# Per-span neighbour-count summing widened from two stored sets to four, with the schedule's credits, piece slots and PSUM sums resized to match

A Trainium2 kernel in raw Bass, reviewed for correctness before it was run.

## The reference

~~~python
import numpy as np
import jax
import jax.numpy as jnp
def _softmax(x, axis=-1):
    return jax.nn.softmax(x, axis=axis)
def _gelu(x):
    return jax.nn.gelu(x, approximate=True)
def _silu(x):
    return jax.nn.silu(x)
def _sigmoid(x):
    return jax.nn.sigmoid(x)
def _layernorm(x, axis=-1, eps=1e-05):
    m = jnp.mean(x, axis=axis, keepdims=True)
    v = jnp.var(x, axis=axis, keepdims=True)
    return (x - m) / jnp.sqrt(v + eps)
def _scatter_add(tgt, idx, src, axis=0):
    return tgt.at[idx].add(src)
def _segment_sum(src, seg, n):
    return jax.ops.segment_sum(src, seg, n)
kernel_name = 'mk_gnn_resnorm_d2_gnn_r8_2f79fb'
def setup_inputs(seed: int=0):
    np.random.seed(seed)
    _w = jnp.asarray
    def _rec_inputs():
        import jax
        import jax.numpy as jnp
        _gk = jax.random.key(seed)
        x = -0.0001006 + 1 * jax.random.normal(jax.random.fold_in(_gk, 1), (6250, 96), jnp.float32)
        _s = jax.random.randint(jax.random.fold_in(_gk, 2), (50000,), 0, 6250, jnp.int32)
        _d = jax.random.randint(jax.random.fold_in(_gk, 3), (50000,), 0, 6250, jnp.int32)
        _loop = jnp.arange(6250, dtype=jnp.int32)
        src = jnp.concatenate([_s, _d, _loop])
        dst = jnp.concatenate([_d, _s, _loop])
        _o = jnp.argsort(dst, stable=True)
        src = src[_o]
        dst = dst[_o]
        edge_attr_96 = -4.21973e-06 + 0.0999841 * jax.random.normal(jax.random.fold_in(_gk, 12), (106250, 96), jnp.float32)
        return (x, src, dst, edge_attr_96)
    x, src, dst, edge_attr_96 = _rec_inputs()
    def _L0_gnn_setup():
        import jax, jax.numpy as jnp
        import numpy as np
        N_NODES = 6250
        N_EDGES = 100000
        HID = 96
        def _gelu(x):
            return jax.nn.gelu(x, approximate=False)
        key = jax.random.key(seed)
        ks = jax.random.split(key, 12)
        s = 1.0 / np.sqrt(HID)
        return {'x_feat': jax.random.normal(ks[0], (N_NODES, HID), jnp.float32), 'bases': jax.random.normal(ks[1], (N_EDGES, HID), jnp.float32) * 0.1, 'W_pre': jax.random.normal(ks[2], (HID, HID), jnp.float32) * s, 'b_pre': jax.random.normal(ks[3], (HID,), jnp.float32) * s, 'W1': jax.random.normal(ks[4], (HID, HID), jnp.float32) * s, 'b1': jax.random.normal(ks[5], (HID,), jnp.float32) * s, 'W2': jax.random.normal(ks[6], (HID, HID), jnp.float32) * s, 'b2': jax.random.normal(ks[7], (HID,), jnp.float32) * s, 'src': jax.random.randint(ks[8], (N_EDGES,), 0, N_NODES, jnp.int32), 'dst': jax.random.randint(ks[9], (N_EDGES,), 0, N_NODES, jnp.int32)}
    _L0_gnn_all = _L0_gnn_setup()
    _L0_gnn_in = {k: v for k, v in _L0_gnn_all.items() if k in ('W_pre', 'b_pre', 'W1', 'b1', 'W2', 'b2')}
    del _L0_gnn_all
    def _L1_gnn_setup():
        import jax, jax.numpy as jnp
        import numpy as np
        N_NODES = 6250
        N_EDGES = 100000
        D_IN = 96
        D_OUT = 96
        key = jax.random.key(seed)
        k1, k2, k3, k4, k5, k6 = jax.random.split(key, 6)
        x = jax.random.normal(k1, (N_NODES, D_IN), dtype=jnp.float32)
        edge_index = jax.random.randint(k2, (2, N_EDGES), 0, N_NODES, dtype=jnp.int32)
        W_lin = jax.random.normal(k3, (D_OUT, D_IN), dtype=jnp.float32) * 0.1
        b_lin = jax.random.normal(k4, (D_OUT,), dtype=jnp.float32) * 0.1
        W_root = jax.random.normal(k5, (D_OUT, D_IN), dtype=jnp.float32) * 0.1
        b_root = jax.random.normal(k6, (D_OUT,), dtype=jnp.float32) * 0.1
        return {'x': x, 'edge_index': edge_index, 'W_lin': W_lin, 'b_lin': b_lin, 'W_root': W_root, 'b_root': b_root}
    _L1_gnn_all = _L1_gnn_setup()
    _L1_gnn_in = {k: v for k, v in _L1_gnn_all.items() if k in ('W_lin', 'b_lin', 'W_root', 'b_root')}
    del _L1_gnn_all
    return {'x': x, 'src': src, 'dst': dst, 'edge_attr_96': edge_attr_96, 'L0_gnn_W_pre': _L0_gnn_in['W_pre'], 'L0_gnn_b_pre': _L0_gnn_in['b_pre'], 'L0_gnn_W1': _L0_gnn_in['W1'], 'L0_gnn_b1': _L0_gnn_in['b1'], 'L0_gnn_W2': _L0_gnn_in['W2'], 'L0_gnn_b2': _L0_gnn_in['b2'], 'L1_gnn_W_lin': _L1_gnn_in['W_lin'], 'L1_gnn_b_lin': _L1_gnn_in['b_lin'], 'L1_gnn_W_root': _L1_gnn_in['W_root'], 'L1_gnn_b_root': _L1_gnn_in['b_root']}
def reference(x, src, dst, edge_attr_96, L0_gnn_W_pre, L0_gnn_b_pre, L0_gnn_W1, L0_gnn_b1, L0_gnn_W2, L0_gnn_b2, L1_gnn_W_lin, L1_gnn_b_lin, L1_gnn_W_root, L1_gnn_b_root):
    import jax
    import jax.numpy as jnp
    def _L0_gnn_ref(x_feat, bases, W_pre, b_pre, W1, b1, W2, b2, src, dst):
        import jax, jax.numpy as jnp
        import numpy as np
        N_NODES = 6250
        N_EDGES = 100000
        HID = 96
        def _gelu(x):
            return jax.nn.gelu(x, approximate=False)
        n = x_feat.shape[0]
        h = _gelu(x_feat @ W_pre + b_pre)
        msg = h[src] * bases
        aggr = jax.ops.segment_sum(msg, dst, num_segments=n)
        x = x_feat + aggr
        y = _gelu(_gelu(x @ W1 + b1) @ W2 + b2)
        return x + y
    def _L1_gnn_ref(x, edge_index, W_lin, b_lin, W_root, b_root):
        import jax, jax.numpy as jnp
        import numpy as np
        N_NODES = 6250
        N_EDGES = 100000
        D_IN = 96
        D_OUT = 96
        src, dst = (edge_index[0], edge_index[1])
        n = x.shape[0]
        deg = jax.ops.segment_sum(jnp.ones(src.shape[0], dtype=x.dtype), dst, num_segments=n)
        dinv = jax.lax.rsqrt(jnp.maximum(deg, 1.0))
        norm = dinv[src] * dinv[dst]
        h = x @ W_lin.T + b_lin
        msgs = h[src] * norm[:, None]
        agg = jax.ops.segment_sum(msgs, dst, num_segments=n)
        out = agg + x @ W_root.T + b_root
        return jax.nn.relu(out)
    edge_index = jnp.stack([src, dst])
    x = _layernorm(x + _L0_gnn_ref(x, edge_attr_96, L0_gnn_W_pre, L0_gnn_b_pre, L0_gnn_W1, L0_gnn_b1, L0_gnn_W2, L0_gnn_b2, src, dst), axis=-1)
    x = _layernorm(x + _L1_gnn_ref(x, edge_index, L1_gnn_W_lin, L1_gnn_b_lin, L1_gnn_W_root, L1_gnn_b_root), axis=-1)
    return x
_drawn_inputs = setup_inputs
def setup_inputs(seed=0):
    import zlib
    import numpy as np
    out = dict(_drawn_inputs(seed))
    spreads = {}
    factors = {'L0_gnn_b_pre': 3.805}
    for name, (base, spread) in spreads.items():
        noise = np.random.default_rng([zlib.crc32(name.encode()), seed]).standard_normal(out[name].shape)
        drawn = base * np.exp(spread * noise) if base else spread * noise
        out[name] = jnp.asarray(drawn.astype(out[name].dtype))
    for name, factor in factors.items():
        out[name] = (out[name] * factor).astype(out[name].dtype)
    return out
~~~

## The kernel before

This version passed the check below.

Parts that the change does not touch are left out, as marked.

~~~python
from contextlib import ExitStack
import concourse.bass as bass
from concourse import mybir
F32 = mybir.dt.float32
BF16 = mybir.dt.bfloat16
I32 = mybir.dt.int32
ALU = mybir.AluOpType
ACT = mybir.ActivationFunctionType
AX = mybir.AxisListType
P = 128
N_NODES, D = 6250, 96
N_EDGES = 106250
EPS = 1e-5
UT = 5
GU = 3
BODY_TILES = N_EDGES // P
REM = N_EDGES - BODY_TILES * P
UNITS = BODY_TILES // UT
TAILS = [P] * (BODY_TILES - UNITS * UT) + [REM]
ALL_UNITS = UNITS + 1
COLS = BODY_TILES + 1
WIDE = 52
GROUPS = WIDE + UNITS - WIDE * GU
GT = GU * UT
WIDE_COLS = WIDE * GT
LAST_COL = (UNITS - 1) * UT
WIN = 128
NARROW = 64
WINDOWS = -(-N_NODES // WIN)
GS, ES, MS = 8, 4, 5
EARLY = 5
EARLY_TILES = EARLY * UT
ROWS_AT = 12
CT = 4
CN = CT * P
NT = -(-N_NODES // P)
NP = NT * P
REST = N_NODES - (NT - 1) * P
WHOLE = tuple(range(0, NT, CT)) + (NT,)
FINE = (0,) + tuple(range(3, NT - 5, CT)) + (NT - 4, NT - 2, NT)
CHUNKS = len(WHOLE) - 1
CUTS = len(FINE) - 1
BATCHES = -(-EARLY_TILES // CT)
XT_AT = (0, 1, 4, 8, CHUNKS)
PHASES = (16, 8)
RATE, RATE_LAST = 1.25, (1.5, 2, 3, 3, 5, 8)
TWO_FROM = 8
LATER = 2
ZS = 5
BY_VECTOR = 2
WD = 5
NW = N_NODES // WD
PAIRS = NW // 2
PK = -(-PAIRS // P)
WK = 2 * PK
KC = NT * WD
BP = 4
BUILDS = -(-PAIRS // BP)
GW = 25
GD = GW * WD
STORES = N_NODES // GD
DN = 2 * GD
SPANS = N_NODES // DN
PS = 8
SPLIT = 12
UPPER = N_NODES - SPLIT * DN
FLAG_AT = 1
BUILD_AT = 3
BUILD_STEP = 0.65
CREDIT = (11.0, 14.0)
LEAST = ((124, 8), (ALL_UNITS - 12, 4), (ALL_UNITS, 2))
SETS = (0, 5, 10, 15, 20, 25, 30, 35, 40, 45, 48, 50)
FINALS = len(SETS) - 1
ROWS = (slice(0, GD // 16 * 16), slice(GD // 16 * 16, GD))
EAGER = 5
EAGER_SPANS = SETS[EAGER] // 2
LOADED = (0, 1, 2, 3, 7, 4, 5, 6)
LOAD_AT, LOAD_STEP = 116, 4
assert REM > 0 and UT * D <= 512 and EARLY <= GS and NW * WD == N_NODES
assert NT % CT == 1 and len(TAILS) == 1 and SETS[-1] == STORES and STORES % 2 == 0 and STORES * GD == N_NODES
assert CUTS - 1 == next(c for c in range(CUTS) if FINE[c] == NT - 2) and FINE[CUTS - 2] == NT - 4
def needed(c):
    part = min(FINE[c + 1] * P, N_NODES) / N_NODES
    edges = N_EDGES * part + 4.4 * (N_EDGES * part * (1 - part)) ** 0.5 + 20
    units = min(-(-int(edges) // (P * UT)), UNITS)
    return GROUPS if c == CUTS - 1 else group_of(units - 1) + 1
def group_of(u):
    return min(u // GU if u < WIDE * GU else WIDE + u - WIDE * GU, GROUPS - 1)
def reach(g):
    return WIN if g < WIDE else NARROW
def first_unit(g):
    return g * GU if g < WIDE else WIDE * GU + g - WIDE
def last_unit(g):
    return UNITS if g == GROUPS - 1 else first_unit(g + 1) - 1
def sizes(u):
    return [P] * UT if u < UNITS else TAILS
def tiles_of_cut(c):
    return FINE[c + 1] - FINE[c]
def last_pair_of(k):
    return (k * GW + GW - 1) // 2
def span_end(e):
    return DN * e + DN
def span_chunk(e):
    return next(c for c in range(CUTS) if FINE[c + 1] * P >= span_end(e))
def phases_of(c):
    return [p for p in range(PHASES[0]) if c < TWO_FROM or p not in (3, 14, 15)]
def schedule():
    order, pieces, runs = [], [], []
    added = [min(last_unit(g) + LATER, ALL_UNITS) for g in range(GROUPS)]
    steps = {u: [] for u in range(ALL_UNITS)}
    at = 0
    for c in range(CUTS - 1):
        at = max(at, added[needed(c) - 1] + 1)
        rate = RATE if c < CUTS - 7 else RATE_LAST[c - (CUTS - 7)]
        phases = phases_of(c)
        for i, p in enumerate(phases):
            steps[min(at + int(i / rate), UNITS)].append((p, c))
        at = at + int((len(phases) - 1) / rate) + 1
    known, summed, apart = 0, [0] * SPANS, [None] * SPANS
    stored = [ALL_UNITS] * STORES
    built = BUILD_AT + int((BUILDS - 1) * BUILD_STEP)
    open_run, waiting, credit = [], [], 0.0
    def upto(e):
        return min(known, CUTS - 2 if e < EAGER_SPANS else CUTS - 1)
    def begin(e):
        to = upto(e)
        is_apart = span_chunk(e) >= known
        takes = None if is_apart else apart[e]
        apart[e] = len(runs) if is_apart else None
        runs.append([e, None, is_apart, takes])
        return [(e, c, len(runs) - 1, c == summed[e], c == to - 1) for c in range(summed[e], to)]
    def emit_piece(u):
        e, c, r, first, last = open_run.pop(0)
        order.append(("piece", len(pieces)))
        pieces.append((e, c, r, first, last))
        runs[r][1] = len(pieces) - 1
        summed[e] = c + 1
        if last:
            waiting.append((u, r))
    def pick(u, least):
        best, most = None, least - 1
        for e in range(SPANS):
            ready = span_chunk(e) < known or e >= SPLIT
            if ready and stored[2 * e + 1] + 4 <= u:
                gain = FINE[upto(e)] - FINE[summed[e]]
                if gain > most:
                    best, most = e, gain
        return best
    def flush(u):
        while waiting and waiting[0][0] < u:
            order.append(("dense", waiting.pop(0)[1]))
    def next_piece(u, least):
        if not open_run:
            e = pick(u, least)
            if e is not None:
                while len(waiting) > 2:
                    order.append(("dense", waiting.pop(0)[1]))
                open_run.extend(begin(e))
        if open_run:
            emit_piece(min(u, UNITS))
    order += [("meta", 0), ("edges", 0)]
    for u in range(ALL_UNITS):
# ... lines 163 to 170 left out
        flush(u)
        order += [("store", k) for k in range(STORES) if stored[k] == u]
        if u >= LOAD_AT and (u - LOAD_AT) % LOAD_STEP == 0 and (u - LOAD_AT) // LOAD_STEP < len(LOADED):
            order.append(("load", LOADED[(u - LOAD_AT) // LOAD_STEP]))
        credit += CREDIT[u > built]
        pairs = []
        for j in range(BUILDS):
            if BUILD_AT + int(j * BUILD_STEP) == u:
                order.append(("build", j))
                pairs += range(j * BP, min(j * BP + BP, PAIRS))
        slots = max(len(pairs), 2 * CT)
        for i in range(slots):
            for k, (p, c) in enumerate(steps[u]):
                if k * slots // len(steps[u]) == i:
                    order.append(("step0", p, c))
                    if p == phases_of(c)[-1]:
                        known = c + 1
            if i == 2 and 0 < u < UNITS:
                order.append(("edges", u + 1))
            if i < len(pairs):
                order.append(("pair", pairs[i]))
                for k in range(STORES):
                    if last_pair_of(k) == pairs[i]:
                        stored[k] = u + 1
            if credit >= CT:
                was = len(pieces)
                if open_run or not (waiting and u <= built + 1):
                    next_piece(u, next(n for until, n in LEAST if u < until))
                if len(pieces) > was:
                    credit -= tiles_of_cut(pieces[-1][1])
                else:
                    credit = min(credit, 2.0 * CT)
    order += [("add", g) for g in range(GROUPS) if added[g] == ALL_UNITS]
    order += [("load", c) for c in range(FINALS) if c not in LOADED]
    while open_run or pick(2 * ALL_UNITS, 1) is not None:
        next_piece(2 * ALL_UNITS, 1)
    flush(2 * ALL_UNITS)
    def step1(c, *ps):
        order.extend(("step1", p, c) for p in ps)
    behind = {0: ((0, 0), (0, 1)), 1: ((0, 2),), 5: ((0, 3), (0, 4), (1, 0), (1, 1)), 12: ((1, 2),)}
    for p in phases_of(CUTS - 1):
        order.append(("step0", p, CUTS - 1))
        order.extend(("step1",) + step for step in behind.get(p, ()))
    done = [x[2] for x in order if x[0:2] == ("step1", 1)]
    for c in range(FINALS + 1):
        if c < FINALS:
            if c >= EAGER:
                step1(c, 0)
            elif c not in done:
                step1(c, 1)
            step1(c, 2, 3)
        if 1 <= c <= FINALS:
            step1(c - 1, 5, 6, 7)
        if c < FINALS:
            step1(c, 4)
    return order, pieces, runs, apart
def build(nc, x, xT_in, src, dst, first, tile_first, tile_rows, edge, edge_tail, W_pre, b_pre, W1, b1, W2, b2,
          WlinT, b_lin, WrootT, b_root, out):
    with ExitStack() as ctx:
        def sb(name, shape, dt=F32):
            return ctx.enter_context(nc.sbuf_tensor(name, shape, dt))
        def sem(name):
            return ctx.enter_context(nc.semaphore(name))
        def sems(name):
            return [sem(name + "_r0"), sem(name + "_r1")]
        table = [nc.dram_tensor("table_h", (NP, D), F32).ap(),
                 nc.dram_tensor("table_t", (NP, D), F32).ap()]
        x2_hbm = nc.dram_tensor("x2_hbm", (NP, D), F32).ap()
        counts_hbm = nc.dram_tensor("counts_hbm", (STORES, P, NT * GD), BF16).ap()
        early_late = sb("early_late", [P, NT * 3 * D // 2])
        xT = early_late[0:D + 1, 0:NP]
        parts = early_late[:].bitcast(BF16).rearrange("p (a q d) -> p a q d", q=3, d=D)
        counts_raw = sb("counts_raw", [P, 2 * NT * GD // 2])
        counts = counts_raw[:].bitcast(BF16).rearrange("p (s a n) -> p s a n", s=2, n=GD)
        below = counts_raw[:, 0:WK * COLS // 2].bitcast(BF16)
        firsts = counts_raw[:, WK * COLS // 2 + 5:WK * COLS // 2 + 5 + COLS].bitcast(I32)
        upper = sb("upper", [D, UPPER])
        wrow = counts_raw[:, 0:PK * 6 * P].bitcast(I32).rearrange("p (k q e) -> p k q e", q=6, e=P)
        piece_raw = sb("piece_raw", [P, PS * CT * DN // 2])
        piece = piece_raw[:].bitcast(BF16).rearrange("p (s h n) -> p s h n", s=PS, h=2)
        hots_raw = sb("hots_raw", [P, 2 * BP * (P + KC)])
        hots = hots_raw[:].bitcast(BF16).rearrange("p (s n) -> p s n", s=2)
        def hot_b(j):
            return hots[:, j % 2, 0:BP * P * 2].rearrange("p (i b w) -> p i b w", i=BP, w=2)
        def hot_k(j):
            return hots[:, j % 2, BP * P * 2:].rearrange("p (i k w) -> p i k w", i=BP, w=2)
        def scratch(raw, q, dt=F32):
            return raw[:, q * WK * P:(q + 1) * WK * P].bitcast(dt).rearrange("p (k e) -> p k e", e=P)
        sel, step_d, step_s = (scratch(piece_raw, q) for q in range(3))
        more_d, more_s, next_d, next_s = (scratch(hots_raw, q // 2)[:, q % 2 * PK:(q % 2 + 1) * PK] for q in range(4))
        is_next = counts_raw[:, PK * 6 * P:PK * 7 * P].rearrange("p (k e) -> p k e", e=P)
        src_i, blk_i = scratch(piece_raw, 0, I32), scratch(piece_raw, 2, I32)
        src_b, src_bf = scratch(hots_raw, 0, I32), scratch(hots_raw, 1)
        valid, key = scratch(piece_raw, 0), scratch(piece_raw, 2)
        sumT = sb("sumT", [D + 1, NP + WIN])
        kb = sb("kb", [P, 2 * WK * P], BF16)
        srcs = sb("srcs", [P, COLS], I32)
# ... lines 268 to 324 left out
        def bank(name, shape):
            return ctx.enter_context(nc.psum_tensor(name, shape, F32))
# ... lines 327 to 424 left out
        s_inv = sems("s_inv")
        order, pieces, runs, apart = schedule()
        def before(item, *of):
            return sum(1 for x in order[:order.index(item)] if x[0:len(of)] == of)
        def added_before(item):
            return before(item, "add")
        def rooted_before(item):
            return sum(1 for x in order[:order.index(item)] if x[0] == "step0" and x[1] == phases_of(x[2])[-1])
        last_pair = order.index(("pair", PAIRS - 1))
        one_bank = sum(1 for r in range(len(runs)) if any(
            x[2] == r and order.index(("piece", q)) < last_pair for q, x in enumerate(pieces)))
        def bank_of(r):
            return 1 if r < one_bank else (r - one_bank) % 2
        def sums(r):
            return bank_q[bank_of(r)]
        def run_before(r):
            return max((v for v in range(r) if bank_of(v) == bank_of(r)), default=None)
        def set_nodes(c):
            return slice(SETS[c] * GD, SETS[c + 1] * GD)
        def chunks_of(c):
            return sum(1 for f in range(CUTS) if FINE[f] * P < set_nodes(c).stop)
        def is_apart(k):
            return apart[k // 2] is not None
        def tiles_in(c, cuts=FINE):
            return cuts[c + 1] - cuts[c]
        def again_0(step):
            for c in range(CUTS):
                for p in phases_of(c):
                    step(p, CUTS + c, c)
        def again_1(step):
            for c in range(FINALS):
                for p in range(PHASES[1]):
                    step(p, FINALS + c, c)
        def out_before(n, c):
            each = 16 * len(ROWS)
# ... lines 460 to 462 left out
        def x_count(n):
            return 32 * (n + 1) + 16 * ((n + 1) // CUTS)
        def nodes_of(c, cuts=FINE):
            return slice(cuts[c] * P, cuts[c + 1] * P)
        def tiles_of(c, cuts=FINE):
            return slice(cuts[c], cuts[c + 1])
        def flat(a):
            return a.rearrange("p t d -> p (t d)")
        def rows_of(tab, c, cuts=FINE):
            return tab[nodes_of(c, cuts), :].rearrange("(t p) d -> p t d", p=P)
        def by_tile(bank, tiles, d=D):
# ... lines 474 to 515 left out
        def _(sp):
            sp.dma_start(w_pre[0:D, :], W_pre).then_inc(s_wpre, 16)
            for q in range(4):
                cols = slice(XT_AT[q] * CN, min(XT_AT[q + 1] * CN, N_NODES))
                sp.dma_start(xT[0:D, cols], xT_in[:, cols]).then_inc(s_xT[q], 16)
            sp.wait_ge(s_pad, 1)
            sp.dma_start(dsts[:, 0:COLS - 1], dst[0]).then_inc(s_dst, 16)
# ... lines 523 to 535 left out
            def load_x(n, c):
# ... lines 537 to 539 left out
                sp.dma_start(xc[:, 0:whole], x[FINE[c] * P:(FINE[c] + whole) * P, :].rearrange("(t p) d -> p t d", p=P)
                             ).then_inc(s_xc, 16)
                cols = min(tiles_in(c) * P, N_NODES - FINE[c] * P)
                sp.dma_start(xTc[0:D, 0:cols], xT_in[:, FINE[c] * P:FINE[c] * P + cols]).then_inc(s_xc, 16)
                if c == CUTS - 1:
                    sp.dma_start(xc[0:REST, whole], x[N_NODES - REST:N_NODES, :]).then_inc(s_xc, 16)
            for u in range(ES):
                load_edges(u)
            for c in range(CHUNKS):
                sp.wait_ge(s_h, c + 1)
                sp.dma_start(rows_of(table[0], c, WHOLE),
                             h_out[:, c % 4, 0:tiles_in(c, WHOLE) * D].rearrange("p (t d) -> p t d", d=D)
                             ).then_inc(s_tab[c % 4], 16)
            for dst_tile, src_ap in ((w1[:], W1), (b1c[:], b1),
                                     (w2[0:D, :], W2), (w2[D:D + 1, :], b2),
                                     (w_lin[0:D, :], WlinT), (w_lin[D:D + 1, :], b_lin),
                                     (w_root[0:D, :], WrootT), (w_root[D:D + 1, :], b_root)):
                sp.dma_start(dst_tile, src_ap).then_inc(s_w, 16)
            sp.wait_ge(s_init, 1)
            load_x(0, 0)
            def store_counts(k):
                sp.wait_ge(s_kept, last_pair_of(k) + 1)
                sp.dma_start(counts_hbm[k], counts[:, k % 2].rearrange("p a n -> p (a n)")
                             ).then_inc(s_store[k % 2], 16)
            def load_piece(q):
                e, c = pieces[q][:2]
                for s in range(2):
                    sp.wait_ge(s_store[s], 16 * (e + 1))
                if q >= PS:
                    sp.wait_ge(s_used, q - PS + 1)
                cols = slice(FINE[c] * GD, FINE[c + 1] * GD)
                sp.dma_start(piece[:, q % PS, :, 0:tiles_in(c) * GD],
                             counts_hbm[2 * e:2 * e + 2, :, cols].rearrange("h b n -> b h n")
                             ).then_inc(s_piece[q % PS], 16)
            def load_last(c):
                if c in (0, 1, 2, 3, 7):
                    for s in range(2):
                        sp.wait_ge(s_store[s], 16 * len(range(s, STORES, 2)))
                elif c in (4, 5, 6):
                    sp.wait_ge(s_pair, PAIRS)
                    for s in range(2):
                        sp.wait_ge(s_store[s], 16 * len(range(s, STORES, 2)))
                else:
                    sp.wait_ge(s_msg, ALL_UNITS)
                cols = slice(FINE[CUTS - 2 if c < EAGER else CUTS - 1] * GD, NT * GD)
                sp.dma_start(last_counts[c], counts_hbm[SETS[c]:SETS[c + 1], :, cols].rearrange("h b n -> b h n")
                             ).then_inc(s_load[c], 16)
            def load_back(n, c):
# ... lines 588 to 595 left out
            def step_0(p, n, c):
                tiles = tiles_in(c)
                if p == 0 and n >= CUTS:
                    load_x(n, c)
# ... lines 600 to 607 left out
            def step_1(p, n, c):
                if p == 0 and n >= FINALS:
                    load_back(n, c)
                if p == 3 and n < FINALS and c + GS < FINALS:
                    load_back(n + GS, c + GS)
                if p == 7:
                    sp.wait_ge(s_y, n + 1)
                    if by_vector(c):
                        sp.wait_ge(s_y_rest, of_its_kind(n, c) + 1)
                    rows = by_rows(out, c)
                    for part in ROWS:
                        sp.dma_start(rows[part], z[part, c % ZS, 0:tiles_in(c, SETS)]).then_inc(s_out[c % ZS], 16)
            stores_sent, loaded, ahead = 0, 0, PS
            for item in order:
                what = item[0]
                if what == "unit":
                    if item[1] + ES < ALL_UNITS:
                        sp.wait_ge(s_msg, item[1] + 1)
                        load_edges(item[1] + ES)
                elif what == "store":
                    store_counts(item[1])
                    stores_sent += 1
                elif what == "piece":
                    ahead = min(item[1] + PS, len(pieces))
                while loaded < ahead and 2 * pieces[loaded][0] + 2 <= stores_sent:
                    load_piece(loaded)
                    loaded += 1
                if what == "step0":
                    step_0(item[1], item[2], item[2])
                elif what == "load":
                    load_last(item[1])
                elif what == "back":
                    load_back(item[1], item[1])
                elif what == "step1":
                    step_1(item[1], item[2], item[2])
            flag_reg = left_flag(sp)
            with sp.If_ne(flag_reg, 0):
# ... lines 645 to 648 left out
                sp.wait_ge(s_lmsg, UNITS + 1)
                for j, k in enumerate(TAILS):
                    sp.dma_start(edg[0:k, 0, j, :], edge_tail[j * P:j * P + k, :]
                                 ).then_inc(s_ledge, 16)
# ... lines 653 to 659 left out
        def _(pool):
# ... lines 661 to 669 left out
            for t in range(EARLY_TILES):
# ... lines 671 to 677 left out
                pool.indirect_dma_start(
                    gath[:, t, :], None, x,
                    bass.IndirectOffsetOnAxis(ap=srcs[:, t:t + 1], axis=0)
                ).then_inc(s_xrows[t // CT], 16)
            pool.iota(win_start[:], [[WIN, WINDOWS]], base=0, channel_multiplier=0,
                      allow_small_or_imprecise_dtypes=True).then_inc(s_const, 1)
# ... lines 684 to 695 left out
            def mean_and_var(n, c):
# ... lines 697 to 706 left out
                pool.wait_ge(s_mean[1], k * 2 + 2)
                pool.tensor_scalar(q, q, D / 4.0, None, ALU.mult).then_inc(s_sum, 1)
                pool.tensor_tensor(m, even, odd, ALU.add)
                pool.wait_ge(s_sum, k + 1)
# ... lines 711 to 735 left out
        def _(act):
# ... lines 737 to 747 left out
            for b in range(BATCHES + 1):
                if b < BATCHES:
                    act.wait_ge(s_xrows_turned, b + 1)
                    cols = slice(0, len(batch(b)) * P)
                    act.copy((x2T, y1)[b % 2][0:D, cols], bank_a[0:D, cols]).then_inc(s_xrows_kept, 1)
                if b > 0:
                    c = CHUNKS + b - 1
# ... lines 755 to 765 left out
            def keep_pair(m):
# ... lines 767 to 769 left out
                if (i == 0 or k_last != k) and k_last >= 2:
                    act.wait_ge(s_store[k_last % 2], 16 * (k_last // 2))
                if k_last == k:
                    act.copy(counts[:, k % 2, :, i * WD:(i + 2) * WD].rearrange("p a (w n) -> p a w n", w=2), counted
# ... lines 774 to 842 left out
            with act.If_ne(flag_reg, 0):
                for r in range(2):
# ... lines 845 to 847 left out
                    act.wait_ge(s_ladd[r], UNITS * WINDOWS + 1)
                    act.copy(slot_idx[:, 0:len(TAILS)], srcs[:, UNITS * UT:COLS]).then_inc(s_lidx[r], 1)
                    (again_0, again_1)[r]((step_0, step_1)[r])
        def general_dve(dve, r, rows):
            if r == 0:
                dve.memset(sumT[:], 0.0).then_inc(s_cleared, 1)
                dve.wait_ge(s_cleared, 1)
                dve.wait_ge(s_const, 2)
                dve.sem_inc(s_lmsg, 1)
            dve.sem_inc(s_ladd[r], 1)
            def general_unit(g, ks):
# ... lines 859 to 861 left out
                if r == 0:
                    dve.wait_ge(s_lgath[0], g * (16 * UT) + 16 * tiles)
                    dve.wait_ge(s_ledge, g * 16 + 16 * (tiles if ks is TAILS else 1))
                    if ks is TAILS:
                        for j, rows_j in enumerate(ks):
# ... lines 867 to 872 left out
                with dve.Fori(0, WINDOWS) as w:
# ... lines 874 to 885 left out
                    dve.tensor_tensor(sumT[0:rows, bass.ds(w * WIN, WIN)],
                                      sumT[0:rows, bass.ds(w * WIN, WIN)],
                                      seg[0:rows, 0:WIN], ALU.add).then_inc(s_ladd[r], 1)
            with dve.Fori(0, UNITS) as g:
                general_unit(g, sizes(0))
            general_unit(UNITS, TAILS)
            dve.wait_ge(s_ladd[r], ALL_UNITS * WINDOWS + 1)
        def node_stage_0(dve, p, n, c):
# ... lines 894 to 903 left out
            if p == 4:
# ... lines 905 to 909 left out
                dve.tensor_scalar(degs[:, 0:tiles], turned[:, :, D], -1.0, 1.0, ALU.add, ALU.max)
                dve.tensor_tensor(rows, xc[:, 0:tiles], turned[:, :, 0:D], ALU.add).then_inc(s_zx, 1)
            if p == 7:
                dve.wait_ge(s_zx, n + 1)
                dve.wait_ge(s_y2, n + 1)
                dve.tensor_tensor(rows, rows, y2[:, 0:tiles], ALU.add).then_inc(s_z, 1)
                dve.wait_ge(s_z, n + 1)
                for t in range(tiles):
# ... lines 918 to 942 left out
            if p == 13:
# ... lines 944 to 950 left out
                dve.tensor_tensor(t, by_tile(bank_a, tiles), by_node, ALU.mult)
                dve.tensor_tensor(high, by_tile(bank_a, tiles), by_node, ALU.mult).then_inc(s_t, 1)
                dve.wait_ge(s_t, n + 1)
                dve.tensor_tensor(rest, t, high, ALU.subtract)
                dve.tensor_tensor(middle, t, high, ALU.subtract).then_inc(s_t1, 1)
                dve.wait_ge(s_t1, n + 1)
                dve.tensor_tensor(low, rest, middle, ALU.subtract).then_inc(s_parts, 1)
            if p == phases_of(c)[-1]:
                dve.wait_ge(s_rmm, n + 1)
                dve.wait_ge(s_x1, n + 1)
                if n < CUTS:
                    dve.wait_ge(s_add, added_before(("step0", p, c)))
                dve.tensor_copy(sumT[0:D, nodes_of(c)], second_bank(c)[0:D, 0:tiles * P]).then_inc(s_base, 1)
        def node_stage_1(dve, p, n, c):
            s, tiles = c % ZS, tiles_in(c, SETS)
# ... lines 966 to 1008 left out
        def _(dve):
            dve.memset(srcs[:, COLS - 1:COLS], 0)
            dve.memset(dsts[:, COLS - 1:COLS], N_NODES - 1)
            dve.memset(xT[:, N_NODES:NP], 0.0).then_inc(s_pad, 1)
            dve.wait_ge(s_pad, 1)
            for q in range(4):
                dve.memset(xT[D:D + 1, XT_AT[q] * CN:min(XT_AT[q + 1] * CN, NP)], 1.0).then_inc(s_ones, 1)
            dve.memset(msg[:, :, :, D:D + 1], 1.0)
            dve.memset(xTc[D:D + 1, :], 1.0)
# ... lines 1018 to 1036 left out
            for c in range(CUTS):
                if taken_at[c + 1] > taken_at[c]:
                    dve.memset(taken[:, taken_at[c]:taken_at[c + 1]], float(P * FINE[c]))
            dve.memset(sumT[:], 0.0).then_inc(s_zero, 1)
            dve.wait_ge(s_dst, 3 * 16)
            dve.memset(rel[:], 0.0).then_inc(s_rel, 1)
# ... lines 1043 to 1062 left out
            dve.tensor_scalar(extent[:, 7:8], extent[:, 6:7], float(WIN - NARROW), None, ALU.add)
            dve.tensor_scalar(extent[:, 4:5], extent[:, 1:2], -1.0, None, ALU.mult).then_inc(s_ext, 1)
            dve.wait_ge(s_ext, 2)
            dve.tensor_tensor(extent[:, 0:1], extent[:, 0:1], extent[:, 7:8], ALU.max).then_inc(s_ext, 1)
            dve.wait_ge(s_ext, 3)
            dve.tensor_scalar(extent[:, 3:4], extent[:, 0:1], -float(WIN - 1), None, ALU.add).then_inc(s_ext, 1)
            dve.wait_ge(s_zero, 1)
            dve.wait_ge(s_init, 1)
            def unit(u):
# ... lines 1072 to 1087 left out
                if u < EARLY:
                    dve.wait_ge(s_h, CHUNKS - (-(u + 1) * UT // CT))
                else:
                    dve.wait_ge(s_gath[u % GS], gathers_before(u))
# ... lines 1092 to 1113 left out
            def merge_windows():
# ... lines 1115 to 1145 left out
                dve.tensor_scalar(blk_i, src_i, 7, None, ALU.arith_shift_right)
                dve.tensor_scalar(src_b, src_i, P - 1, None, ALU.bitwise_and).then_inc(s_merge, 1)
                wait()
                dve.tensor_scalar(valid, step_d, float(WD), None, ALU.is_lt)
# ... lines 1150 to 1157 left out
            def judge():
# ... lines 1159 to 1166 left out
                dve.wait_ge(s_ext, 7)
                dve.tensor_scalar(flag[:], worst[:, 3:4], 0.0, None, ALU.is_gt).then_inc(s_flag, 1)
            def build_hots(j):
                n, w = pairs_in(j), j * BP * 2
                keys, blocks = (kb[:, q * WK * P + w:q * WK * P + w + 2 * n].rearrange("p (i w) -> p i w", w=2)
                                for q in range(2))
                if j == 0:
                    dve.wait_ge(s_kb, 5)
                if j >= 2:
                    dve.wait_ge(s_pair, (j - 1) * BP)
                dve.tensor_tensor(hot_b(j)[:, 0:n], iota_b.unsqueeze(1).to_broadcast([P, n, P, 2]),
                                  blocks.unsqueeze(2).to_broadcast([P, n, P, 2]), ALU.is_equal)
                dve.tensor_tensor(hot_k(j)[:, 0:n], iota_k.unsqueeze(1).to_broadcast([P, n, KC, 2]),
                                  keys.unsqueeze(2).to_broadcast([P, n, KC, 2]), ALU.is_equal).then_inc(s_hots, 1)
            def dense(r):
                e, q, is_apart, takes = runs[r]
                run_sum = sums(r)[0:D, 0:DN]
                high = upper[:, (e - SPLIT) * DN:(e - SPLIT) * DN + DN] if e >= SPLIT else None
                if is_apart:
                    total = high
                else:
                    total = sumT[0:D, e * DN:e * DN + DN]
                    dve.wait_ge(s_base, span_chunk(e) + 1)
                    dve.wait_ge(s_add, added_before(("dense", r)))
                if r > 0:
                    dve.wait_ge(s_dense, r)
                if takes is not None:
                    dve.tensor_tensor(total, total, high, ALU.add).then_inc(s_taken, 1)
                    dve.wait_ge(s_taken, sum(1 for v in runs[:r + 1] if v[3] is not None))
                dve.wait_ge(s_used, q + 1)
                if is_apart and not any(v[0] == e and v[2] for v in runs[:r]):
                    dve.tensor_copy(total, run_sum).then_inc(s_dense, 1)
                else:
                    dve.tensor_tensor(total, total, run_sum, ALU.add).then_inc(s_dense, 1)
            for item in order:
                what = item[0]
# ... lines 1203 to 1226 left out
        def _(pe):
# ... lines 1228 to 1307 left out
            def begin_run(r):
                if run_before(r) is not None:
                    hold(s_dense, run_before(r) + 1)
                elif bank_of(r) == 1:
                    hold(s_kb, 2)
                else:
                    hold(s_kept, PAIRS)
            def sum_piece(q):
                e, c, r, first, last = pieces[q]
                if first:
                    begin_run(r)
                hold_parts(c)
                pe.wait_ge(s_piece[q % PS], 16 * (q // PS + 1))
                for i in range(tiles_in(c)):
                    rows = piece[:, q % PS, :, i * GD:(i + 1) * GD]
                    for part in range(3):
                        mm = pe.matmul(sums(r)[0:D, 0:DN], parts[:, FINE[c] + i, part, :], rows,
                                       start=(first and i == 0 and part == 0),
                                       stop=(last and i == tiles_in(c) - 1 and part == 2))
                mm.then_inc(s_used, 1)
            def step_0(p, n, c):
                tiles = tiles_in(c)
                if p == 1:
                    if n > 0:
                        hold(s_t, n)
                        hold(s_base, n)
                    else:
                        hold(s_kb, 5)
                        hold(s_flag, 1)
# ... lines 1337 to 1366 left out
            def turn_set(n, c):
# ... lines 1368 to 1375 left out
                elif c >= 5:
                    hold(s_t, n // FINALS * CUTS + CUTS)
                    hold(s_base, n // FINALS * CUTS + CUTS)
                tiles = tiles_in(c, SETS)
                for t in range(tiles):
                    k = SETS[c] + t
                    last = pe.matmul(set_bank(c)[0:GD, t * (D + 1):(t + 1) * (D + 1)],
                                     sumT[:, k * GD:(k + 1) * GD], ident[0:D + 1, 0:D + 1], start=(t == 0),
                                     stop=(n >= FINALS and t == tiles - 1), is_transpose=True)
                    if n < FINALS and is_apart(k):
                        last = pe.matmul(set_bank(c)[0:GD, t * (D + 1):t * (D + 1) + D],
                                         upper[:, k * GD - SPLIT * DN:(k + 1) * GD - SPLIT * DN], ident[0:D, 0:D],
                                         start=False, stop=False)
                return last
            def add_counts(c, f):
                hold_parts(f)
                pe.wait_ge(s_load[c], 16)
                first = FINE[CUTS - 2 if c < EAGER else CUTS - 1]
                tiles = tiles_in(c, SETS)
                for t in reversed(range(tiles)):
                    if f < CUTS - 1 and (SETS[c] + t) // 2 >= EAGER_SPANS:
                        continue
                    for i in range(FINE[f], FINE[f + 1]):
                        for part in range(3):
                            last = pe.matmul(set_bank(c)[0:GD, t * (D + 1):t * (D + 1) + D],
                                             last_counts[c][:, t, (i - first) * GD:(i - first + 1) * GD],
                                             parts[:, i, part, :], start=False,
                                             stop=((f, t, i, part) == (CUTS - 1, 0, NT - 1, 2)))
                return last
            def step_1(p, n, c):
                if p == 0:
                    last = turn_set(n, c)
                    if n >= FINALS:
                        last.then_inc(s_aggn, 1)
                if p == 1 and n < FINALS:
                    add_counts(c, CUTS - 2)
                if p == 2 and n < FINALS:
                    add_counts(c, CUTS - 1).then_inc(s_aggn, 1)
            for item in order:
# ... lines 1415 to 1428 left out
            with pe.If_ne(flag_reg, 0):
                for r in range(2):
                    rows = (D + 1, D)[r]
                    def general_unit(g, ks, r=r, rows=rows):
                        tiles = len(ks)
                        with pe.Fori(0, WINDOWS) as w:
# ... lines 1435 to 1449 left out
def kernel(**inputs):
# ... lines 1451 to 1477 left out
    d = {k: nc.dram_tensor(f"in_{k}", v.shape, mybir.dt.from_np(v.dtype), kind="ExternalInput").ap()
         for k, v in arrays.items()}
    out = nc.dram_tensor("out_y", (N_NODES, D), F32, kind="ExternalOutput").ap()
# ... lines 1481 to 1487 left out
~~~

## The change

The second layer's aggregation multiplies bf16 count blocks by the three-part split of `t`, one span of nodes at a time. This version makes a span four stored sets (500 nodes) instead of two, so each stationary load of `parts` serves a 500-column matmul. The piece ring drops to four slots of double size, spans fall from 25 to 13 with a half-width last one, and costs, gains and credit limits are rescaled to keep the same work per unit. Waits, store counts and slices come from `span_sets(e)` and `span_nodes(e)`.

~~~diff
--- before.py
+++ after.py
@@ -58,12 +58,13 @@
 BUILDS = -(-PAIRS // BP)
 GW = 25
 GD = GW * WD
 STORES = N_NODES // GD
-DN = 2 * GD
-SPANS = N_NODES // DN
-PS = 8
-SPLIT = 12
+HALVES = 4
+DN = HALVES * GD
+SPANS = -(-STORES // HALVES)
+PS = 4
+SPLIT = 6
 UPPER = N_NODES - SPLIT * DN
 FLAG_AT = 1
 BUILD_AT = 3
 BUILD_STEP = 0.65
@@ -72,13 +73,13 @@
 SETS = (0, 5, 10, 15, 20, 25, 30, 35, 40, 45, 48, 50)
 FINALS = len(SETS) - 1
 ROWS = (slice(0, GD // 16 * 16), slice(GD // 16 * 16, GD))
 EAGER = 5
-EAGER_SPANS = SETS[EAGER] // 2
+EAGER_SPANS = SETS[EAGER] // HALVES
 LOADED = (0, 1, 2, 3, 7, 4, 5, 6)
 LOAD_AT, LOAD_STEP = 116, 4
 assert REM > 0 and UT * D <= 512 and EARLY <= GS and NW * WD == N_NODES
-assert NT % CT == 1 and len(TAILS) == 1 and SETS[-1] == STORES and STORES % 2 == 0 and STORES * GD == N_NODES
+assert NT % CT == 1 and len(TAILS) == 1 and SETS[-1] == STORES and STORES * GD == N_NODES
 assert CUTS - 1 == next(c for c in range(CUTS) if FINE[c] == NT - 2) and FINE[CUTS - 2] == NT - 4
 def needed(c):
     part = min(FINE[c + 1] * P, N_NODES) / N_NODES
     edges = N_EDGES * part + 4.4 * (N_EDGES * part * (1 - part)) ** 0.5 + 20
@@ -97,10 +98,16 @@
 def tiles_of_cut(c):
     return FINE[c + 1] - FINE[c]
 def last_pair_of(k):
     return (k * GW + GW - 1) // 2
+def span_sets(e):
+    return range(HALVES * e, min(HALVES * e + HALVES, STORES))
 def span_end(e):
-    return DN * e + DN
+    return GD * span_sets(e).stop
+def span_nodes(e):
+    return slice(DN * e, span_end(e))
+def cost_of(e, c):
+    return tiles_of_cut(c) * len(span_sets(e)) // 2
 def span_chunk(e):
     return next(c for c in range(CUTS) if FINE[c + 1] * P >= span_end(e))
 def phases_of(c):
     return [p for p in range(PHASES[0]) if c < TWO_FROM or p not in (3, 14, 15)]
@@ -140,10 +147,10 @@
     def pick(u, least):
         best, most = None, least - 1
         for e in range(SPANS):
             ready = span_chunk(e) < known or e >= SPLIT
-            if ready and stored[2 * e + 1] + 4 <= u:
-                gain = FINE[upto(e)] - FINE[summed[e]]
+            if ready and stored[span_sets(e)[-1]] + 4 <= u:
+                gain = (FINE[upto(e)] - FINE[summed[e]]) * len(span_sets(e)) // 2
                 if gain > most:
                     best, most = e, gain
         return best
     def flush(u):
@@ -191,16 +198,16 @@
                 order.append(("pair", pairs[i]))
                 for k in range(STORES):
                     if last_pair_of(k) == pairs[i]:
                         stored[k] = u + 1
-            if credit >= CT:
+            if credit >= 2 * CT:
                 was = len(pieces)
                 if open_run or not (waiting and u <= built + 1):
                     next_piece(u, next(n for until, n in LEAST if u < until))
                 if len(pieces) > was:
-                    credit -= tiles_of_cut(pieces[-1][1])
+                    credit -= cost_of(*pieces[-1][0:2])
                 else:
-                    credit = min(credit, 2.0 * CT)
+                    credit = min(credit, 4.0 * CT)
     order += [("add", g) for g in range(GROUPS) if added[g] == ALL_UNITS]
     order += [("load", c) for c in range(FINALS) if c not in LOADED]
     while open_run or pick(2 * ALL_UNITS, 1) is not None:
         next_piece(2 * ALL_UNITS, 1)
@@ -246,9 +253,9 @@
         firsts = counts_raw[:, WK * COLS // 2 + 5:WK * COLS // 2 + 5 + COLS].bitcast(I32)
         upper = sb("upper", [D, UPPER])
         wrow = counts_raw[:, 0:PK * 6 * P].bitcast(I32).rearrange("p (k q e) -> p k q e", q=6, e=P)
         piece_raw = sb("piece_raw", [P, PS * CT * DN // 2])
-        piece = piece_raw[:].bitcast(BF16).rearrange("p (s h n) -> p s h n", s=PS, h=2)
+        piece = piece_raw[:].bitcast(BF16).rearrange("p (s h n) -> p s h n", s=PS, h=HALVES)
         hots_raw = sb("hots_raw", [P, 2 * BP * (P + KC)])
         hots = hots_raw[:].bitcast(BF16).rearrange("p (s n) -> p s n", s=2)
         def hot_b(j):
             return hots[:, j % 2, 0:BP * P * 2].rearrange("p (i b w) -> p i b w", i=BP, w=2)
@@ -443,9 +450,9 @@
             return slice(SETS[c] * GD, SETS[c + 1] * GD)
         def chunks_of(c):
             return sum(1 for f in range(CUTS) if FINE[f] * P < set_nodes(c).stop)
         def is_apart(k):
-            return apart[k // 2] is not None
+            return apart[k // HALVES] is not None
         def tiles_in(c, cuts=FINE):
             return cuts[c + 1] - cuts[c]
         def again_0(step):
             for c in range(CUTS):
@@ -563,14 +570,15 @@
                              ).then_inc(s_store[k % 2], 16)
             def load_piece(q):
                 e, c = pieces[q][:2]
                 for s in range(2):
-                    sp.wait_ge(s_store[s], 16 * (e + 1))
+                    sp.wait_ge(s_store[s], 16 * len(range(s, span_sets(e).stop, 2)))
                 if q >= PS:
                     sp.wait_ge(s_used, q - PS + 1)
                 cols = slice(FINE[c] * GD, FINE[c + 1] * GD)
-                sp.dma_start(piece[:, q % PS, :, 0:tiles_in(c) * GD],
-                             counts_hbm[2 * e:2 * e + 2, :, cols].rearrange("h b n -> b h n")
+                sets = span_sets(e)
+                sp.dma_start(piece[:, q % PS, 0:len(sets), 0:tiles_in(c) * GD],
+                             counts_hbm[sets.start:sets.stop, :, cols].rearrange("h b n -> b h n")
                              ).then_inc(s_piece[q % PS], 16)
             def load_last(c):
                 if c in (0, 1, 2, 3, 7):
                     for s in range(2):
@@ -628,9 +636,9 @@
                     store_counts(item[1])
                     stores_sent += 1
                 elif what == "piece":
                     ahead = min(item[1] + PS, len(pieces))
-                while loaded < ahead and 2 * pieces[loaded][0] + 2 <= stores_sent:
+                while loaded < ahead and span_sets(pieces[loaded][0]).stop <= stores_sent:
                     load_piece(loaded)
                     loaded += 1
                 if what == "step0":
                     step_0(item[1], item[2], item[2])
@@ -1179,14 +1187,15 @@
                 dve.tensor_tensor(hot_k(j)[:, 0:n], iota_k.unsqueeze(1).to_broadcast([P, n, KC, 2]),
                                   keys.unsqueeze(2).to_broadcast([P, n, KC, 2]), ALU.is_equal).then_inc(s_hots, 1)
             def dense(r):
                 e, q, is_apart, takes = runs[r]
-                run_sum = sums(r)[0:D, 0:DN]
-                high = upper[:, (e - SPLIT) * DN:(e - SPLIT) * DN + DN] if e >= SPLIT else None
+                nodes = span_nodes(e)
+                run_sum = sums(r)[0:D, 0:nodes.stop - nodes.start]
+                high = upper[:, nodes.start - SPLIT * DN:nodes.stop - SPLIT * DN] if e >= SPLIT else None
                 if is_apart:
                     total = high
                 else:
-                    total = sumT[0:D, e * DN:e * DN + DN]
+                    total = sumT[0:D, nodes]
                     dve.wait_ge(s_base, span_chunk(e) + 1)
                     dve.wait_ge(s_add, added_before(("dense", r)))
                 if r > 0:
                     dve.wait_ge(s_dense, r)
@@ -1318,11 +1327,11 @@
                     begin_run(r)
                 hold_parts(c)
                 pe.wait_ge(s_piece[q % PS], 16 * (q // PS + 1))
                 for i in range(tiles_in(c)):
-                    rows = piece[:, q % PS, :, i * GD:(i + 1) * GD]
+                    rows = piece[:, q % PS, 0:len(span_sets(e)), i * GD:(i + 1) * GD]
                     for part in range(3):
-                        mm = pe.matmul(sums(r)[0:D, 0:DN], parts[:, FINE[c] + i, part, :], rows,
+                        mm = pe.matmul(sums(r)[0:D, 0:len(span_sets(e)) * GD], parts[:, FINE[c] + i, part, :], rows,
                                        start=(first and i == 0 and part == 0),
                                        stop=(last and i == tiles_in(c) - 1 and part == 2))
                 mm.then_inc(s_used, 1)
             def step_0(p, n, c):
@@ -1392,9 +1401,9 @@
                 pe.wait_ge(s_load[c], 16)
                 first = FINE[CUTS - 2 if c < EAGER else CUTS - 1]
                 tiles = tiles_in(c, SETS)
                 for t in reversed(range(tiles)):
-                    if f < CUTS - 1 and (SETS[c] + t) // 2 >= EAGER_SPANS:
+                    if f < CUTS - 1 and (SETS[c] + t) // HALVES >= EAGER_SPANS:
                         continue
                     for i in range(FINE[f], FINE[f + 1]):
                         for part in range(3):
                             last = pe.matmul(set_bank(c)[0:GD, t * (D + 1):t * (D + 1) + D],
~~~

## The check

The check is the build for the chip, then a run in the instruction-level simulator with its race detector on. The run must end, and the outputs must be finite and agree with the reference within bounds. The ways it can end:

A. it passes
B. a data race: two accesses to the same memory (SBUF, PSUM or DRAM) that nothing orders, a PSUM bank conflict among them
C. a semaphore race: a wait that different increments can meet, or an increment or clear that is not ordered with a wait and can change what the wait sees
D. deadlock or hang: instructions wait on each other for ever, whether the build finds the cycle, the simulator stops, or the run times out
E. NaN or inf turns up in an output or on the way
F. wrong values: finite, but they differ from the reference by more than the check allows
G. a read of memory that was never written or still holds another tile's data, or an access out of bounds
H. the build refuses the kernel: no space, an operand or instruction that the hardware rules do not allow, or a check of the builder such as low-precision accumulation
I. the chip stops the program with an error

## The review, before the run

**Sizes and indices, safe.**
- `piece_raw` stays at 4·4·500/2 = 4000 words, and its inner `n` stays 500 = CT·GD.
- `SPLIT*DN` stays 3000, so `upper` is unchanged. Span 12 maps to columns 3000..3250.
- `EAGER_SPANS` = 25//4 = 6 still covers sets 0..23. Set 24 lies in span 6, and `add_counts` skips it for cut 12 as before.
- Only span 12 (sets 48, 49) stays apart at the end, as before.
- The output is 500 fp32 columns, within the 512 of a PSUM bank by the Trainium skill's PSUM page. The declaration of `bank_q` is not shown.

**Piece loads, safe.**
- `16 * len(range(s, span_sets(e).stop, 2))` gives 2e+2 stores per parity, and 25 for span 12.
- A later store of the same parity cannot be in flight early, because `keep_pair` waits for the store two sets back.
- Slot reuse waits `s_used >= q - PS + 1`, and `s_piece[q % PS]` counts one load per use.
- At piece i, SP waits for `s_used >= i`, the same distance as before.

**Dense adds, safe in values.** `span_nodes` clips span 12 to 250 columns. `s_base`, `s_taken` and `s_used` keep their meaning. The three-part split is untouched.

**Least trusted: run order against the two sum banks.** After the pairs, run r uses the bank of run r-2. PE's `begin_run` does `hold(s_dense, run_before(r) + 1)`.

`next_piece` emits a waiting dense only `while len(waiting) > 2`; the rest wait for `flush` in the next unit. So a third run begun in one unit has its first piece in the order before the dense it needs. This is harmless only if DVE can reach that dense without later PE work.

Trace the end of the new schedule:
- Cut 11 ends at unit 160, slot 5, so `known` = 12. Each full span then gains 4 and costs 4; span 12 gains 2 and costs 2. The threshold is now 8.
- Unit 160: credit 16; spans 0, 1, 2 leave 4.
- Unit 161: 18; spans 3, 4, 5 leave 6.
- Unit 162: 20; spans 6, 7, 8, 9 leave 4. All their denses are out by `flush(163)`.
- Unit 163: 18; span 10 in slot 0, span 11 in slot 1 (credit 10), span 12 in slot 2 (gain 2 meets `least` 2). Nothing is left to pick.

Cut 12 starts at unit 163 with `RATE_LAST` 8, one phase per slot: 0, 1, 2, 4, 5, 6, 7, 8. The order is therefore p0, span 10, p1, span 11, p2, span 12, p4, p5, p6, p7, p8, then `flush(164)` with span 10's dense.

When span 12 begins, `waiting` has exactly two entries, so nothing is popped. PE stops at its first piece until span 10's dense has run.

DVE must first pass p7, which says `dve.wait_ge(s_y2, n + 1)`. `y2` is the second GELU and needs the W2 matmul, which follows the first GELU. Those PE lines are not shown, but the phase layout and the `behind` table place W2 at about p5, behind the blocked piece in PE's queue. PE waits for DVE, DVE for ACT, ACT for PE.

**Why the old numbers escaped.** With 25 spans at cost 2 and threshold 4, unit 163 started seven runs in slots 0 to 6. From slot 3 on, each new run popped an older dense, in slots 3 to 5 between p4 and p7, so PE always got past p5 before DVE reached p7.

Units 131, 141, 153, 160 and 161 with three runs each, and the four-run 162 and 165, have no later step-0 phase before the next flush. Unit 158 starts only two runs. Up to unit 105 a new run waits until `waiting` is empty.

Chances: A 13%, B 4%, C 2%, D 73%, E 1%, F 3%, G 1%, H 3%, I 0%.

Forecast: D

## The result

The version deadlocked.

~~~text
DeadlockException: Deadlock detected!
simulate(): machine quiescent with 67 timeline(s) still parked — deadlock:
  core 0 I-10432: parked on SemWait { wait: SyncWait { sync_type: semaphore, id: 207, ant_name: Some("s_y2"), wait_mode: sem_ge_imm, wait_value: Some(13), wait_reg: None }, receive_overhead_ns: 7 }
  core 0 I-10434: parked on DeviceAcquire { device: Engine { engine: DVE, component: WAIT_STAGE }, role: OTHER, parts: DeviceParts { mask: 65535, mode: 0 } }
  core 0 I-10435: parked on DeviceAcquire { device: Engine { engine: DVE, component: WAIT_STAGE }, role: OTHER, parts: DeviceParts { mask: 65535, mode: 0 } }
  core 0 I-10437: parked on DeviceAcquire { device: Engine { engine: DVE, component: WAIT_STAGE }, role: OTHER, parts: DeviceParts { mask: 65535, mode: 0 } }
  core 0 I-10438: parked on DeviceAcquire { device: Engine { engine: DVE, component: WAIT_STAGE }, role: OTHER, parts: DeviceParts { mask: 65535, mode: 0 } }
  core 0 I-10439: parked on DeviceAcquire { device: Engine { engine: DVE, component: WAIT_STAGE }, role: OTHER, parts: DeviceParts { mask: 65535, mode: 0 } }
  core 0 I-10441: parked on DeviceAcquire { device: Engine { engine: DVE, component: WAIT_STAGE }, role: OTHER, parts: DeviceParts { mask: 65535, mode: 0 } }
  core 0 I-10442: parked on DeviceAcquire { device: Engine { engine: DVE, component: WAIT_STAGE }, role: OTHER, parts: DeviceParts { mask: 65535, mode: 0 } }
  core 0 I-10443: parked on DeviceAcquire { device: Engine { engine: DVE, component: WAIT_STAGE }, role: OTHER, parts: DeviceParts { mask: 65535, mode: 0 } }
  core 0 I-10451: parked on DeviceAcquire { device: Engine { engine: DVE, component: ISSUE_QUEUE }, role: OTHER, parts: DeviceParts { mask: 65535, mode: 0 } }
  core 0 I-1270: parked on SemWait { wait: SyncWait { sync_type: semaphore, id: 178, ant_name: Some("s_msg"), wait_mode: sem_ge_imm, wait_value: Some(165), wait_reg: None }, receive_overhead_ns: 0 }
  core 0 I-18108: parked on SemWait { wait: SyncWait { sync_type: semaphore, id: 134, ant_name: Some("s_dense"), wait_mode: sem_ge_imm, wait_value: Some(95), wait_reg: None }, receive_overhead_ns: 29 }
  core 0 I-18110: parked on DeviceAcquire { device: Engine { engine: PE, component: WAIT_STAGE }, role: OTHER, parts: DeviceParts { mask: 65535, mode: 0 } }
  core 0 I-18111: parked on DeviceAcquire { device: Engine { engine: PE, component: WAIT_STAGE }, role: OTHER, parts: DeviceParts { mask: 65535, mode: 0 } }
  core 0 I-18112: parked on DeviceAcquire { device: Engine { engine: PE, comp
~~~

## The repair

A later version passed the same check. Against the failing version:

~~~diff
--- before.py
+++ after.py
@@ -154,19 +154,19 @@
                     best, most = e, gain
         return best
     def flush(u):
         while waiting and waiting[0][0] < u:
             order.append(("dense", waiting.pop(0)[1]))
     def next_piece(u, least):
         if not open_run:
             e = pick(u, least)
             if e is not None:
-                while len(waiting) > 2:
+                while len(waiting) > 1:
                     order.append(("dense", waiting.pop(0)[1]))
                 open_run.extend(begin(e))
         if open_run:
             emit_piece(min(u, UNITS))
     order += [("meta", 0), ("edges", 0)]
     for u in range(ALL_UNITS):
         order.append(("unit", u))
         if u == 0:
             order.append(("edges", 1))
~~~

## Why

The cause is the line `while len(waiting) > 2:` in `next_piece`, which the change left alone. After the pairs there are two sum banks, and `begin_run` makes run r wait with `hold(s_dense, run_before(r) + 1)`, where `run_before(r)` is r-2. With the bound at 2, `next_piece` can begin run r while r-2 and r-1 both sit in `waiting`. The dense add of r-2 then stands later in `order` than the first piece of run r.

The tool names both ends. DVE is parked on `s_y2` at 13. That is `dve.wait_ge(s_y2, n + 1)` with n = 12, phase 7 of cut 12. PE is parked on `s_dense` at 95, the dense add of run 94. The one-bank period ends with the pairs, about unit 104, and cut 12 comes long after it, so the run that waits is 96.

The places in `order` follow from the code. Cut 12 has `RATE_LAST` 8, so its phases 0, 1, 2, 4, 5, 6, 7, 8 fall in one unit, one per slot, each ahead of that slot's piece. By the review's count this is unit 163, and three one-piece runs begin in slots 0, 1 and 2. The order is:
- p0, first run, p1, second run, p2, third run;
- p4, p5, p6, p7, p8;
- the next unit's `flush`, which holds the first run's dense.

When the third run begins, `waiting` holds exactly two entries, so nothing is popped. No fourth run begins in the unit to pop it.

On PE, the third run's first matmul comes before the cut's later phases. It waits for the first run's dense. On DVE, that dense comes after p7. DVE stops at p7, waiting for `y2`. The producers of `y2` are in lines left out; by the review's inference its W2 matmul lies at about p5, behind PE's blocked piece. PE waits for DVE, and DVE waits for work behind PE.

The change supplied the timing. `HALVES = 4`, the halved span count, `cost_of` and `credit >= 2 * CT` give fewer, larger runs, so this unit has exactly three. The version before had the same bound and passed. By the review's count it began seven runs there, and from slot 3 on each new one popped an older dense in time.

The repair changes only that line, to `while len(waiting) > 1:`. A run begins only when `open_run` is empty, so every earlier run is already in `waiting` or popped. Popping down to one entry leaves at most r-1, whose sums are in the other bank. The dense of r-2 then always precedes run r's first piece. In the one-bank period the test `not (waiting and u <= built + 1)` already keeps a new run back. This is a cure: it removes the backward dependence for every credit setting that keeps two banks, and no wait is weakened.

Three things stay open. The absolute run numbers were not counted from the schedule. The engine parked on `s_msg` at 165 is not identified; it fits as a consequence, since DVE is stuck. The other 60-odd parked timelines are mostly not printed.

## On a chip

It would hang on a chip too, because the cycle is made of in-order engine queues and semaphore waits that can never be met. The Trainium skill's page "Debugging Trainium Hangs" lists unsatisfiable semaphore waits among the causes of a kernel hang, and its TensorE page says matmuls stay in program order, so PE could not step past the blocked piece; this was not run on a chip.

## The review in hindsight

The forecast was right, and so were both waits: the tool shows `s_y2` at 13 and `s_dense` at 95, the two ends the review named. The step that decided it was "When span 12 begins, `waiting` has exactly two entries, so nothing is popped", laid beside the one-phase-per-slot rate of cut 12.

One real weakness is that the trace starts from "Unit 160: credit 16" without deriving it, so the count of three runs in unit 163 is not fully shown; 16 is the cap in `credit = min(credit, 4.0 * CT)`. The unit itself does not rest on the credit, since the start of cut 12 comes from `needed` and `added`. The place of the W2 matmul was inferred, and the review said so.

It also stopped at the particular schedule. With two alternating banks, run r waits for an item placed later in the order unless r-2's dense stands before it, so at most one run may be left waiting when a new one begins if every such wait is to be met by an earlier item. That shows the bound 2 to be too loose without any credit count, and it points at the one-line repair.

## What to carry to other kernels

When a build-time scheduler orders work for several in-order engines, check that every wait is met by an item placed earlier in that order, or by one that its engine can reach without later work of the waiting engine. With B alternating banks, at most B-1 finished but undrained runs may be left when a new run begins, if every wait for a bank is to be met by an item placed earlier. A change of block size, cost or credit can expose a bound that was too loose all along, so trace the unit where the most steps fall together, and do not take an earlier pass as proof of the bound.
